# Patch-embedding tower with decayed linear attention, MLP and top-2 expert routing

A Trainium2 kernel in Tile, and a series of changes to it. Each change is traced through the code, then its result is given.

Tokens go through the kernel in blocks of 512, in a loop that is unrolled in Python: one trip works on three consecutive blocks, `back`, `front` and `ahead`, and prepares a fourth, `later`. For each block GpSimd and VectorE form interpolation points in `pts`, TensorE multiplies them by `wino` into `h`, and normalisation, a scanned attention, an MLP and a top-2 router follow. `dispatch` scatters each token's row twice into the DRAM buffer `xreg`, sorted by expert; `account` and `entries` list the 256-row blocks that are full (at the end the part-filled ones too), and `group` loads, multiplies and adds them into `out` in a software pipeline of `loaded`, `turned` and `half`. Tile derives the waits from tile accesses and slot releases, except where `declare_no_dep` and the no-dep groups remove an edge between DMAs that touch different rows.

## The inputs

The reference program's inputs, by name, type and shape:

~~~text
x: float32 [4, 64, 512, 64]
L0_tok_W: float32 [256, 1152]
L0_attn_Wq: float32 [256, 256]
L0_attn_bq: float32 [256]
L0_attn_Wk: float32 [256, 256]
L0_attn_bk: float32 [256]
L0_attn_Wv: float32 [256, 256]
L0_attn_bv: float32 [256]
L0_attn_decay: float32 [256]
L0_attn_ln1_g: float32 [256]
L0_attn_ln1_b: float32 [256]
L0_attn_W1: float32 [1024, 256]
L0_attn_b1: float32 [1024]
L0_attn_W2: float32 [256, 1024]
L0_attn_b2: float32 [256]
L0_attn_ln2_g: float32 [256]
L0_attn_ln2_b: float32 [256]
L0_ffn_router_w: float32 [8, 256]
L0_ffn_w1: float32 [8, 256, 256]
L0_ffn_b1: float32 [8, 256]
L0_ffn_w2: float32 [8, 256, 256]
L0_ffn_b2: float32 [8, 256]
~~~

## The kernel

This version passes the check below.

~~~python
from contextlib import ExitStack
import numpy as np
import concourse.bass as bass
import concourse.tile as tile
from concourse import mybir
from concourse.bass import ds, ts
from concourse.masks import make_identity
from concourse._compat import with_exitstack
F32 = mybir.dt.float32
BF16 = mybir.dt.bfloat16
I32 = mybir.dt.int32
U32 = mybir.dt.uint32
AF = mybir.ActivationFunctionType
ALU = mybir.AluOpType
AX = mybir.AxisListType
SP = mybir.EngineType.SP
PSUM = bass.MemoryType.PSUM
P = 128
PATCH, STRIDE = 16, 8
NF = PATCH // 2 + 1
EPS = 1e-5
TERMS = sorted(list(range(NF)) + [NF + f for f in range(1, NF - 1)], key=lambda r: r % NF % 2)
NT = len(TERMS)
J = STRIDE // 2
BQ, BK, BV, DEC, G1, B1, G2, B2, MB1 = 0, 2, 4, 6, 8, 10, 12, 14, 16
TT = 4
BLK = TT * P
GR = 256
RI = GR // P
PER_BLK = 2 * BLK // GR
NEXP = 8
ROW = 260
C_COEF = 0
C_DIAG = C_COEF + J * NT
C_TID = C_DIAG + P // 2
C_IOTA = C_TID + TT
C_BASE = C_IOTA + NEXP
C_PADT = C_BASE + NEXP
C_N = C_PADT + RI
def sizes(tokens):
    cap = -(-tokens // GR) * GR + GR
    slots = 2 * tokens // GR + NEXP - 1
    return cap, slots
@with_exitstack
def vit_tower_kernel(
    ctx: ExitStack,
    tc: tile.TileContext,
    x: bass.AP,
    cst: bass.AP,
    wtok: bass.AP,
    wqkv: bass.AP,
    vecs: bass.AP,
    w1: bass.AP,
    w2: bass.AP,
    mb2: bass.AP,
    rw: bass.AP,
    ew: bass.AP,
    out: bass.AP,
    PER: int,
    VB: int,
):
    nc = tc.nc
    D = wtok.shape[2]
    H = w1.shape[1]
    E = NEXP
    KD, KH = D // P, H // P
    XC = x.shape[1]
    NBLK = x.shape[0] // P
    TOK = NBLK * BLK
    NQ = P // VB
    CAP, SLOTS = sizes(TOK)
    EW = ew.shape[1]
    LASTB = E * CAP // GR
    const = ctx.enter_context(tc.tile_pool(name="const", bufs=1))
    xpool = ctx.enter_context(tc.tile_pool(name="xp", bufs=2))
    dram = ctx.enter_context(tc.tile_pool(name="dram", bufs=1, space=bass.MemoryType.DRAM))
    xreg = dram.tile([E * CAP + GR, ROW], F32, name="xreg")
    one = ctx.enter_context(tc.tile_pool(name="one", bufs=1))
    two = ctx.enter_context(tc.tile_pool(name="two", bufs=2))
    three = ctx.enter_context(tc.tile_pool(name="three", bufs=3))
    small = ctx.enter_context(tc.tile_pool(name="small", bufs=2))
    p_mm = ctx.enter_context(tc.tile_pool(name="p_mm", bufs=4, space=PSUM))
    p_tm = ctx.enter_context(tc.tile_pool(name="p_tm", bufs=3, space=PSUM))
    p_sm = ctx.enter_context(tc.tile_pool(name="p_sm", bufs=1, space=PSUM))
    ctx_prep = ExitStack()
    prep = ctx_prep.enter_context(tc.tile_pool(name="prep", bufs=1))
    cs_sb = const.tile([P, cst.shape[1]], F32)
    nc.scalar.dma_start(out=cs_sb, in_=cst)
    wino = [const.tile([P, J, D], F32, name=f"wino{i}") for i in range(5)]
    wf = prep.tile([P, NT // 2, D], F32, name="wf")
    for par in range(2):
        cs = slice(par * NT // 4, (par + 1) * NT // 4)
        nc.scalar.dma_start(out=wf[:, cs, :], in_=wtok[:, cs, :])
    dft = prep.tile([P, J, NT // 2, P], F32, name="dft")
    for j in range(J):
        wide = [P, NT, P // 2]
        nc.vector.tensor_tensor(
            dft[:, j].rearrange("q r (h c) -> q (r h) c", h=2),
            cs_sb[:, C_COEF + j * NT : C_COEF + (j + 1) * NT].unsqueeze(2).to_broadcast(wide),
            cs_sb[:, C_DIAG : C_DIAG + P // 2].unsqueeze(1).to_broadcast(wide),
            ALU.mult,
        )
    for j in range(J):
        ps = p_mm.tile([P, 2, D], F32, name="mm")
        for par in range(2):
            for r in range(NT // 4):
                c = par * NT // 4 + r
                nc.tensor.matmul(
                    ps[:, par, :], lhsT=dft[:, j, c, :], rhs=wf[:, c, :], start=r == 0, stop=r == NT // 4 - 1
                )
        nc.scalar.copy(wino[1][:, j, :], ps[:, 0, :])
        nc.scalar.activation(wino[2][:, j, :], ps[:, 1, :], AF.Copy, scale=-1.0 / 3.0)
        half = prep.tile([P, 2, D], F32, name="half")
        nc.vector.tensor_scalar(half, ps, 0.5, None, ALU.mult)
        nc.vector.tensor_tensor(wino[0][:, j, :], half[:, 0, :], half[:, 1, :], ALU.add)
        nc.vector.scalar_tensor_tensor(wino[3][:, j, :], half[:, 1, :], -1.0 / 3.0, half[:, 0, :], ALU.mult, ALU.add)
        nc.vector.tensor_tensor(wino[4][:, j, :], wino[1][:, j, :], ps[:, 1, :], ALU.subtract)
    ctx_prep.close()
    vec = const.tile([P, vecs.shape[1]], F32)
    nc.scalar.dma_start(out=vec, in_=vecs)
    wqkv_sb = const.tile([P, 3, KD, D], F32)
    nc.scalar.dma_start(out=wqkv_sb, in_=wqkv.rearrange("w (k p) d -> p w k d", p=P))
    w1_sb = const.tile([P, KD, H], F32)
    nc.scalar.dma_start(out=w1_sb, in_=w1.rearrange("(k p) h -> p k h", p=P))
    w2_sb = const.tile([P, KH, D], F32)
    nc.scalar.dma_start(out=w2_sb, in_=w2.rearrange("(k p) d -> p k d", p=P))
    rw_sb = const.tile([P, KD, 32], F32)
    nc.gpsimd.memset(rw_sb, 0.0)
    nc.scalar.dma_start(out=rw_sb[:, :, 0:E], in_=rw.rearrange("(k p) e -> p k e", p=P))
    mb2_sb = const.tile([P, D], F32)
    nc.scalar.dma_start(out=mb2_sb, in_=mb2.partition_broadcast(P))
    ident = const.tile([P, P], F32)
    make_identity(nc, ident)
    before = const.tile([P, P], BF16)
    nc.gpsimd.memset(before, 1.0)
    nc.gpsimd.affine_select(
        before, before, pattern=[[1, P]], compare_op=ALU.is_gt, fill=0.0, base=0, channel_multiplier=-1
    )
    every = const.tile([P, P], BF16)
    nc.gpsimd.memset(every, 1.0)
    iota_e = cs_sb[:, C_IOTA : C_IOTA + E]
    starts = cs_sb[:, C_BASE + 1 : C_BASE + E]
    nidx = cs_sb[:, C_N : C_N + SLOTS]
    pad = const.tile([P, RI, ROW], F32)
    nc.gpsimd.memset(pad, 0.0)
    nc.gpsimd.tensor_copy(pad[:, :, D], cs_sb[:, C_PADT : C_PADT + RI])
    nc.gpsimd.memset(pad[:, :, D + 1 : D + 2], -1.0)
    pad_dma = nc.sync.dma_start(out=xreg[E * CAP : E * CAP + GR, :].rearrange("(p i) c -> p i c", i=RI), in_=pad)
    tc.add_to_no_dep_group("scatter", pad_dma.ins)
    nc.sync.dma_start(out=out[TOK : TOK + GR, :].rearrange("(p i) d -> p i d", i=RI), in_=pad[:, :, 0:D])
    tab = const.tile([P, SLOTS], F32)
    nc.vector.memset(tab, 0.0)
    cur = const.tile([P, E], F32, name="cur0")
    nc.vector.tensor_scalar(cur, cs_sb[:, C_BASE : C_BASE + E], float(GR), None, ALU.mult)
    filled = cs_sb[:, C_BASE : C_BASE + E]
    total = const.tile([P, 1], F32, name="total0")
    nc.vector.memset(total, 0.0)
    ones_e = const.tile([P, E], F32)
    nc.vector.memset(ones_e, 1.0)
    many = ctx.enter_context(tc.tile_pool(name="many", bufs=12))
    four = ctx.enter_context(tc.tile_pool(name="four", bufs=4))
    def rsqrt(v, name):
        n = v.shape[1]
        half = small.tile([P, n], I32, name=f"{name}_i")
        nc.vector.tensor_scalar(half, v.bitcast(I32), 1, None, ALU.logical_shift_right)
        yi = small.tile([P, n], I32, name=f"{name}_y")
        nc.vector.tensor_scalar(yi, half, -1.0, float(0x5F3759DF), ALU.mult, ALU.add)
        y = yi.bitcast(F32)
        a = small.tile([P, n], F32, name=f"{name}_a")
        for _ in range(3):
            nc.vector.tensor_tensor(a, y, y, ALU.mult)
            nc.vector.scalar_tensor_tensor(a, a, -0.5, v, ALU.mult, ALU.mult)
            nc.vector.scalar_tensor_tensor(y, a, 1.5, y, ALU.add, ALU.mult)
        return y
    def stats(src, twice=False):
        st = small.tile([P, TT, 6], F32, name="st")
        mv = small.tile([P, TT, 2], F32, name="mv")
        for t in range(TT):
            nc.vector.bn_stats(st[:, t, :], src[:, t, :])
            nc.vector.bn_aggr(mv[:, t, :], st[:, t, :])
        n = 2 if twice else 1
        ve = small.tile([P, n * TT], F32, name=f"ve{n}")
        nc.vector.tensor_scalar(ve[:, 0:TT], mv[:, :, 1], EPS, None, ALU.add)
        if twice:
            nc.vector.tensor_scalar(ve[:, TT:], mv[:, :, 1], 1.0 + EPS, EPS * EPS, ALU.mult, ALU.add)
        return mv, rsqrt(ve, f"rs{n}")
    def normalize(dst, src, mv, r):
        for t in range(TT):
            nc.vector.tensor_scalar(
                dst[:, t, 0:D], src[:, t, :], mv[:, t, 0:1], r[:, t : t + 1], ALU.subtract, ALU.mult
            )
    def to_features(src, natural, g=None, b=None):
        dst = three.tile([P, KD, BLK], F32, name="hT")
        for k in range(KD):
            ps = p_mm.tile([P, BLK], F32, name="mm")
            for t in range(TT):
                nc.tensor.transpose(ps[:, ts(t, P)], src[:, t, ts(k, P)], ident)
            o, i = dst[:, k, :], ps
            if not natural:
                o = o.rearrange("f (p a) -> f a p", a=TT)
                i = ps.rearrange("f (a p) -> f a p", a=TT)
            if g is None:
                nc.scalar.copy(o, i)
            else:
                nc.scalar.activation(
                    o, i, AF.Identity, bias=vec[:, b + k : b + k + 1], scale=vec[:, g + k : g + k + 1]
                )
        return dst
    def feature_mm(w, rhs, m):
        ps = p_mm.tile([P, BLK], F32, name="mm")
        for k in range(KD):
            nc.tensor.matmul(ps, lhsT=w[:, k, ts(m, P)], rhs=rhs[:, k, :], start=k == 0, stop=k == KD - 1)
        return ps
    class Block:
        def __init__(self, k):
            self.k = k
        def points(self):
            xt = xpool.tile([P, XC], F32, name="xt")
            nc.sync.dma_start(out=xt, in_=x[ts(self.k, P), :])
            n0 = J * VB * (NQ + 1)
            first = xt[:, 0:n0].rearrange("q (a n) -> q a n", n=NQ + 1)
            s0, s4 = first[:, :, 0:NQ], first[:, :, 1:]
            rest = xt[:, n0:].rearrange("q (i a n) -> q i a n", i=3, n=NQ)
            s1, s2, s3 = rest[:, 0], rest[:, 1], rest[:, 2]
            self.pts = two.tile([P, 5, J, P], F32, name="pts")
            p = self.pts.rearrange("q w j (v n) -> q w (j v) n", n=NQ)
            u = p[:, 3]
            nc.gpsimd.tensor_tensor(u, s3, s1, ALU.subtract)
            nc.gpsimd.tensor_tensor(p[:, 1], s1, s2, ALU.add)
            nc.gpsimd.tensor_tensor(p[:, 1], p[:, 1], u, ALU.subtract)
            nc.gpsimd.tensor_tensor(p[:, 2], s1, s2, ALU.subtract)
            nc.gpsimd.tensor_tensor(p[:, 0], s0, s2, ALU.subtract)
            nc.gpsimd.tensor_tensor(p[:, 4], s4, s2, ALU.subtract)
        def points2(self):
            p = self.pts
            for i, by in ((2, 3.0), (0, 2.0)):
                nc.vector.scalar_tensor_tensor(p[:, i], p[:, i], by, p[:, 3], ALU.mult, ALU.add)
            nc.vector.scalar_tensor_tensor(p[:, 4], p[:, 3], -2.0, p[:, 4], ALU.mult, ALU.add)
        def tokens(self):
            def product(ps, i):
                for j in range(J):
                    nc.tensor.matmul(
                        ps, lhsT=self.pts[:, i, j, :], rhs=wino[i][:, j, :], start=j == 0, stop=j == J - 1
                    )
            self.h = h = three.tile([P, TT, D], F32, name="h")
            ps = p_tm.tile([P, 2, D], F32, name="tm")
            product(ps[:, 0, :], 1)
            product(ps[:, 1, :], 2)
            m = two.tile([P, D], F32, name="m")
            nc.scalar.copy(m, ps[:, 1, :])
            st = two.tile([P, 2, D], F32, name="st2")
            nc.vector.tensor_tensor(st[:, 0, :], ps[:, 0, :], m, ALU.add)
            nc.vector.tensor_tensor(st[:, 1, :], ps[:, 0, :], m, ALU.subtract)
            ps = p_tm.tile([P, D], F32, name="tm")
            product(ps, 3)
            for i in range(TT):
                nc.vector.scalar_tensor_tensor(h[:, i, :], ps, float(2**i), st[:, i % 2, :], ALU.mult, ALU.add)
            ps = p_tm.tile([P, 2, D], F32, name="tm")
            product(ps[:, 0, :], 0)
            product(ps[:, 1, :], 4)
            ends = h[:, 0 : TT : TT - 1, :]
            nc.vector.tensor_tensor(ends, ps, ends, ALU.add)
        def norm1(self):
            mv, r = stats(self.h, True)
            self.r1 = r[:, 0:TT]
            self.z = two.tile([P, TT, D], F32, name="z")
            normalize(self.z, self.h, mv, r[:, TT:])
            self.shift = small.tile([P, TT], F32, name="shift")
            nc.vector.scalar_tensor_tensor(self.shift, mv[:, :, 0], -1.0, self.r1, ALU.mult, ALU.mult)
        def features1(self):
            self.hT = to_features(self.z, False, G1, B1)
        def qkv(self, carry):
            hT = self.hT
            ks = one.tile([P, KD, BLK], F32, name="ks")
            self.ret = mem = two.tile([P, KD, BLK], F32, name="mem")
            for m in range(KD):
                at = slice(m, m + 1)
                pk = feature_mm(wqkv_sb[:, 1], hT, m)
                nc.scalar.activation(ks[:, m, :], pk, AF.Identity, bias=vec[:, BK + m : BK + m + 1])
                pv = feature_mm(wqkv_sb[:, 2], hT, m)
                nc.vector.scalar_tensor_tensor(
                    ks[:, m, :], pv, vec[:, BV + m : BV + m + 1], ks[:, m, :], ALU.add, ALU.mult
                )
                nc.vector.tensor_tensor_scan(
                    mem[:, m, :],
                    vec[:, DEC + m : DEC + m + 1].to_broadcast([P, BLK]),
                    ks[:, m, :],
                    0.0 if self.k % PER == 0 else carry[:, at],
                    ALU.mult,
                    ALU.add,
                )
                nc.vector.tensor_copy(carry[:, at], mem[:, m, BLK - 1 : BLK])
                pq = feature_mm(wqkv_sb[:, 0], hT, m)
                nc.vector.scalar_tensor_tensor(
                    mem[:, m, :], pq, vec[:, BQ + m : BQ + m + 1], mem[:, m, :], ALU.add, ALU.mult
                )
        def norm2(self):
            h, x1 = self.h, two.tile([P, TT, D], F32, name="z")
            for g in range(2):
                ps = p_tm.tile([P, 2, D], F32, name="tm")
                for a in range(2):
                    for k in range(KD):
                        cols = self.ret[:, k, 2 * g + a : BLK : TT]
                        nc.tensor.transpose(ps[:, a, ts(k, P)], cols, ident)
                for a in range(2):
                    t = 2 * g + a
                    nc.vector.scalar_tensor_tensor(
                        x1[:, t, :], h[:, t, :], self.r1[:, t : t + 1], ps[:, a, :], ALU.mult, ALU.add
                    )
            mv, r = stats(x1)
            for t in range(TT):
                nc.vector.scalar_tensor_tensor(
                    h[:, t, :], x1[:, t, :], self.shift[:, t : t + 1], h[:, t, :], ALU.add, ALU.add
                )
            normalize(x1, x1, mv, r)
            nc.gpsimd.tensor_tensor(h, h, mb2_sb.unsqueeze(1).to_broadcast([P, TT, D]), ALU.add)
            self.z = x1
        def features2(self):
            self.hT = to_features(self.z, True, G2, B2)
        def mlp1(self):
            self.aT = aT = one.tile([P, KH, BLK], F32, name="aT")
            for m in range(KH):
                ps = feature_mm(w1_sb, self.hT, m)
                nc.scalar.activation(aT[:, m, :], ps, AF.Relu, bias=vec[:, MB1 + m : MB1 + m + 1])
        def mlp2(self):
            h, aT = self.h, self.aT
            for t2 in range(TT // 2):
                ps = p_tm.tile([P, 2, D], F32, name="tm")
                for i in range(2):
                    for k in range(KH):
                        nc.tensor.matmul(
                            ps[:, i, :],
                            lhsT=aT[:, k, ts(t2 * 2 + i, P)],
                            rhs=w2_sb[:, k, :],
                            start=k == 0,
                            stop=k == KH - 1,
                        )
                nc.vector.tensor_tensor(h[:, ts(t2, 2), :], ps, h[:, ts(t2, 2), :], ALU.add)
        def norm3(self):
            h = self.h
            self.row = row = two.tile([P, TT, ROW], F32, name="row")
            mv, r = stats(h)
            normalize(row, h, mv, r)
            nc.gpsimd.tensor_tensor(h, h, row[:, :, 0:D], ALU.add)
            dma = nc.sync.dma_start(
                out=out[ts(self.k, BLK), :].rearrange("(p a) d -> p a d", a=TT),
                in_=h,
            )
            tc.declare_no_dep(dma.ins, group="add", reason="no row of these tokens has been dispatched yet")
        def features3(self):
            self.hT = to_features(self.row, True)
        def logits(self):
            tokT = self.hT
            lps = p_sm.tile([P, P], F32, name="sm")
            for k in range(KD):
                for t in range(TT):
                    nc.tensor.matmul(
                        lps[32 * t : 32 * t + 32, :],
                        lhsT=rw_sb[:, k, :],
                        rhs=tokT[:, k, ts(t, P)],
                        start=k == 0,
                        stop=k == KD - 1,
                    )
            lf = one.tile([P, P], F32, name="lf")
            nc.scalar.copy(lf, lps)
            lt = p_sm.tile([P, TT, 32], F32, name="sm")
            nc.tensor.transpose(lt.rearrange("p t e -> p (t e)"), lf, ident)
            self.lg = one.tile([P, TT, E], F32, name="lg")
            nc.vector.tensor_copy(self.lg, lt[:, :, 0:E])
        def route(self):
            lg = self.lg
            mx = one.tile([P, TT, 8], F32, name="mx")
            ix = one.tile([P, TT, 8], U32, name="ix")
            for t in range(TT):
                nc.vector.max(mx[:, t, :], lg[:, t, :])
                nc.vector.max_index(ix[:, t, :], mx[:, t, :], lg[:, t, :])
            ef = one.tile([P, TT, 2], F32, name="ef")
            nc.vector.tensor_copy(ef, ix[:, :, 0:2])
            ex = one.tile([P, TT], F32, name="ex")
            nc.vector.tensor_tensor(ex, mx[:, :, 1], mx[:, :, 0], ALU.subtract)
            nc.scalar.activation(ex, ex, AF.Tanh, scale=0.5)
            wide = [P, TT, 2, E]
            oh = one.tile(wide, BF16, name="oh")
            nc.vector.tensor_tensor(
                oh,
                ef.unsqueeze(3).to_broadcast(wide),
                iota_e.unsqueeze(1).unsqueeze(1).to_broadcast(wide),
                ALU.is_equal,
            )
            ohs = one.tile([P, TT + 1, E], BF16, name="ohs")
            nc.vector.memset(ohs[:, TT, :], 0.0)
            nc.vector.tensor_tensor(ohs[:, 0:TT, :], oh[:, :, 0, :], oh[:, :, 1, :], ALU.add)
            self.picked = ef, ex, oh, ohs
        def dispatch(self):
            nonlocal cur
            row, (ef, ex, oh, ohs) = self.row, self.picked
            wide = [P, TT, 2, E]
            ps = p_sm.tile([P, TT + 1, E], F32, name="sm")
            nc.tensor.matmul(ps, lhsT=before, rhs=ohs, start=True, stop=False)
            for t in range(TT):
                nc.tensor.matmul(
                    ps[:, t + 1 :, :],
                    lhsT=every,
                    rhs=ohs[:, t : t + 1, :].to_broadcast([P, TT - t, E]),
                    start=False,
                    stop=t == TT - 1,
                )
            rows = small.tile([P, TT + 1, E], F32, name="rows")
            nc.vector.tensor_tensor(rows, ps, cur.unsqueeze(1).to_broadcast([P, TT + 1, E]), ALU.add)
            cur = rows[:, TT, :]
            pick = one.tile(wide, F32, name="pick")
            nc.vector.tensor_tensor(pick, oh, rows[:, 0:TT, :].unsqueeze(2).to_broadcast(wide), ALU.mult)
            pf = one.tile([P, TT, 2], F32, name="pf")
            nc.vector.tensor_reduce(pf, pick, AX.X, ALU.add)
            pos = small.tile([P, TT, 2], I32, name="pos")
            nc.vector.tensor_copy(pos, pf)
            nc.vector.tensor_scalar(row[:, :, D + 2], ex, 0.5, 0.5, ALU.mult, ALU.add)
            nc.vector.tensor_scalar(row[:, :, D + 3], ex, -1.0, None, ALU.mult)
            nc.vector.tensor_copy(row[:, :, D + 1], ef[:, :, 0])
            nc.vector.tensor_scalar(row[:, :, D], cs_sb[:, C_TID : C_TID + TT], float(self.k * BLK), None, ALU.add)
            for t in range(TT):
                for i in range(2):
                    dma = nc.gpsimd.indirect_dma_start(
                        out=xreg,
                        out_offset=bass.IndirectOffsetOnAxis(ap=pos[:, t, i : i + 1], axis=0),
                        in_=row[:, t, :],
                        in_offset=None,
                    )
                    tc.declare_no_dep(dma.ins, group="scatter", reason="no row is written twice")
                    tc.declare_no_dep(dma.ins, group="load", reason="a row is read only after it is written")
                    tc.add_to_no_dep_group("scatter", dma.ins)
    def account(lo, hi, past=0.0):
        nonlocal filled, total
        q = small.tile([P, E], F32, name="q")
        nc.vector.tensor_scalar(q, cur, past, 1.0 / GR, ALU.add, ALU.mult)
        nc.vector.tensor_scalar(q, q, -(GR - 1.0) / (2.0 * GR), None, ALU.add)
        nc.vector.tensor_scalar(q, q, 2.0**23, 2.0**23, ALU.add, ALU.subtract)
        new = one.tile([P, E], F32, name="new")
        nc.vector.tensor_tensor(new, q, filled, ALU.subtract)
        upto = one.tile([P, E], F32, name="upto")
        nc.vector.tensor_tensor_scan(upto, ones_e, new, total, ALU.mult, ALU.add)
        first = one.tile([P, E], F32, name="first")
        nc.vector.tensor_tensor(first, upto, new, ALU.subtract)
        w = hi - lo
        wide = [P, w, E]
        def over(a):
            return a.unsqueeze(1).to_broadcast(wide)
        rel = one.tile([P, w, E], F32, name="rel")
        is_in = one.tile([P, w, E], F32, name="is_in")
        nc.vector.tensor_tensor(rel, nidx[:, lo:hi].unsqueeze(2).to_broadcast(wide), over(first), ALU.subtract)
        nc.vector.tensor_tensor(is_in, rel, over(new), ALU.is_lt)
        nc.vector.scalar_tensor_tensor(is_in, rel, 0.0, is_in, ALU.is_ge, ALU.mult)
        nc.vector.tensor_tensor(rel, rel, over(filled), ALU.add)
        nc.vector.scalar_tensor_tensor(rel, rel, -float(LASTB), is_in, ALU.add, ALU.mult)
        found = one.tile([P, w], F32, name="found")
        nc.vector.tensor_reduce(found, rel, AX.X, ALU.add)
        nc.vector.tensor_tensor(tab[:, lo:hi], tab[:, lo:hi], found, ALU.add)
        filled, total = q, upto[:, E - 1 : E]
        keep = small.tile([P, 1], F32, name="keep")
        nc.vector.tensor_copy(keep, total)
        total = keep
    def entries(lo, hi):
        n = hi - lo
        code = one.tile([P, n], F32, name="code")
        nc.vector.tensor_scalar(code, tab[:, lo:hi], float(LASTB), None, ALU.add)
        wide = [P, n, E - 1]
        ge = one.tile(wide, F32, name="ge7")
        nc.vector.tensor_tensor(
            ge, code.unsqueeze(2).to_broadcast(wide), starts.unsqueeze(1).to_broadcast(wide), ALU.is_ge
        )
        ex = small.tile([P, n], F32, name="gexp")
        nc.vector.tensor_reduce(ex, ge, AX.X, ALU.add)
        at = small.tile([P, 2, n], I32, name="at")
        nc.vector.tensor_scalar(at[:, 0, :], code, float(GR), None, ALU.mult)
        nc.vector.tensor_scalar(at[:, 1, :], ex, float(P), None, ALU.mult)
        return [(at, ex, i) for i in range(n)]
    def load_group(entry):
        at, ex, i = entry
        first = nc.values_load(
            at[0:1, 0, i : i + 1],
            engines=[SP],
            min_val=0,
            max_val=E * CAP,
            skip_runtime_bounds_check_because="a row block's number is at most that of the padding's",
        )
        wrow = nc.values_load(
            at[0:1, 1, i : i + 1],
            engines=[SP],
            min_val=0,
            max_val=(E - 1) * P,
            skip_runtime_bounds_check_because="it counts at most E - 1 starts",
        )
        xg = three.tile([P, RI, ROW], F32, name="xg")
        dma = nc.sync.dma_start(out=xg, in_=xreg[ds(first, GR), :].rearrange("(p i) c -> p i c", i=RI))
        tc.add_to_no_dep_group("load", dma.ins)
        wg = four.tile([P, EW], F32, name="wg")
        nc.sync.dma_start(out=wg, in_=ew[ds(wrow, P), :])
        return xg, wg, ex[:, i : i + 1]
    def turn(xg, wg, ex):
        ps = p_mm.tile([P, KD, GR], F32, name="mm")
        for k in range(KD):
            for i in range(RI):
                nc.tensor.transpose(ps[:, k, ts(i, P)], xg[:, i, ts(k, P)], ident)
        xT = two.tile([P, KD, GR], F32, name="xT")
        nc.scalar.copy(xT, ps)
        return xT, xg, wg, ex
    def expert1(xT, xg, wg, ex):
        ps = p_mm.tile([P, KD, GR], F32, name="mm")
        ge = two.tile([P, KD, GR], F32, name="ge")
        for m in range(KD):
            for k in range(KD):
                nc.tensor.matmul(
                    ps[:, m, :], lhsT=wg[:, k * D + m * P : k * D + (m + 1) * P], rhs=xT[:, k, :],
                    start=k == 0, stop=k == KD - 1,
                )
        for m in range(KD):
            c = 5 * D + m
            nc.scalar.activation(ge[:, m, :], ps[:, m, :], AF.Gelu, bias=wg[:, c : c + 1])
        gate = many.tile([P, RI], F32, name="gate")
        nc.vector.scalar_tensor_tensor(gate, xg[:, :, D + 1], ex, xg[:, :, D + 3], ALU.is_equal, ALU.mult)
        nc.vector.tensor_tensor(gate, gate, xg[:, :, D + 2], ALU.add)
        tid = many.tile([P, RI], I32, name="tid")
        nc.vector.tensor_copy(tid, xg[:, :, D])
        return ge, wg, gate, tid
    def expert2(ge, wg, gate, tid):
        ps = p_tm.tile([P, RI, D], F32, name="tm")
        for i in range(RI):
            for k in range(KD):
                nc.tensor.matmul(
                    ps[:, i, :], lhsT=ge[:, k, ts(i, P)], rhs=wg[:, (2 + k) * D : (3 + k) * D],
                    start=k == 0, stop=k == KD - 1,
                )
        y = two.tile([P, RI, D], F32, name="y")
        nc.vector.tensor_tensor(y, ps, wg[:, 4 * D : 5 * D].unsqueeze(1).to_broadcast([P, RI, D]), ALU.add)
        first = None
        for i in range(RI):
            nc.vector.tensor_scalar(y[:, i, :], y[:, i, :], gate[:, i : i + 1], None, ALU.mult)
            dma = nc.gpsimd.indirect_dma_start(
                out=out,
                out_offset=bass.IndirectOffsetOnAxis(ap=tid[:, i : i + 1], axis=0),
                in_=y[:, i, :],
                in_offset=None,
                compute_op=ALU.add,
            )
            if first is not None:
                tc.declare_no_dep(dma.ins, first, reason="an expert has no token twice")
            first = dma.ins
            tc.add_to_no_dep_group("add", dma.ins)
    ready, loaded, turned, half = [], [], [], []
    def load_some():
        while ready and len(loaded) < 2:
            loaded.append(load_group(ready.pop(0)))
    def group():
        for _ in range(PER_BLK // 4):
            work = loaded[:1], turned[:1], half[:1]
            del loaded[:1], turned[:1], half[:1]
            turned.extend(turn(*a) for a in work[0])
            half.extend(expert1(*a) for a in work[1])
            for a in work[2]:
                expert2(*a)
            load_some()
    listed = 0
    carry = const.tile([P, KD], F32, name="carry")
    front = back = None
    ahead = Block(0)
    ahead.points()
    ahead.points2()
    for k in range(-1, NBLK + 1):
        if back:
            back.mlp1()
        if k + 2 < NBLK:
            later = Block(k + 2)
            later.points()
        if front:
            front.features1()
            group()
            front.qkv(carry)
        if k == 0:
            ahead.points2()
        if back:
            back.mlp2()
            back.norm3()
        if front:
            front.norm2()
        if k + 1 < NBLK:
            ahead.tokens()
            ahead.norm1()
        if 0 <= k < NBLK - 2:
            later.points2()
        if back:
            back.features3()
        group()
        if back:
            back.logits()
            back.route()
        if front:
            front.features2()
        group()
        group()
        if back:
            back.dispatch()
            done = back.k + 1
            account(max(0, PER_BLK * (done - 1) - NEXP + 1), PER_BLK * done)
            upto = max(0, PER_BLK * done - NEXP + 1)
            if upto > listed:
                ready += entries(listed, upto)
                listed = upto
        back, front, ahead = front, ahead, later
    while ready or loaded or turned or half:
        load_some()
        group()
    ends = one.tile([P, E], I32, name="ends")
    nc.vector.tensor_copy(ends, cur)
    for e in range(E):
        end = nc.values_load(
            ends[0:1, e : e + 1],
            engines=[SP],
            min_val=0,
            max_val=E * CAP - GR,
            skip_runtime_bounds_check_because="an expert has each token once, and a region one row block more",
        )
        dma = nc.sync.dma_start(out=xreg[ds(end, GR), :].rearrange("(p i) c -> p i c", i=RI), in_=pad)
        tc.declare_no_dep(dma.ins, group="scatter", reason="no row is written twice")
        tc.declare_no_dep(dma.ins, group="load", reason="a row is read only after it is written")
        tc.add_to_no_dep_group("scatter", dma.ins)
    account(PER_BLK * NBLK - NEXP + 1, SLOTS, GR - 1.0)
    ready += entries(listed, SLOTS)
    load_some()
    while ready or loaded or turned or half:
        group()
def _constants(tokens):
    cap, slots = sizes(tokens)
    t = np.arange(PATCH)[:, None]
    f = np.arange(NF)[None, :]
    a = 2 * np.pi * ((t * f) % PATCH) / PATCH
    full = np.concatenate([np.cos(a), -np.sin(a)], axis=1) / np.sqrt(PATCH)
    full = full[:STRIDE, TERMS].reshape(2, J, NT // 2, 2).transpose(3, 1, 2, 0).reshape(2, J * NT)
    coef = np.repeat(full, P // 2, axis=0)
    diag = np.tile(np.eye(P // 2), (2, 1))
    p = np.arange(P)[:, None]
    tid = TT * p + np.arange(TT)[None, :]
    ones = np.ones((P, 1))
    e = np.arange(NEXP)[None, :]
    padt = tokens + RI * p + np.arange(RI)[None, :]
    parts = [coef, diag, tid, ones * e, ones * e * (cap // GR), padt, ones * np.arange(slots)[None, :]]
    return np.concatenate(parts, axis=1).astype(np.float32)
def kernel(**inputs):
    import concourse.bacc as bacc
    from concourse.bass_utils import run_bass_kernel_spmd
    a = {k.removeprefix("L0_"): np.asarray(v) for k, v in inputs.items()}
    def columns(v):
        return v.reshape(-1, P).T
    def by_partition(w):
        e, d, f = w.shape
        return w.reshape(e, d // P, P, f).transpose(0, 2, 1, 3).reshape(e, P, d // P * f)
    vecs = [
        columns(a[f"attn_{n}"])
        for n in ("bq", "bk", "bv", "decay", "ln1_g", "ln1_b", "ln2_g", "ln2_b", "b1")
    ]
    B, C, T, V = a["x"].shape
    VB = BLK // (T // STRIDE)
    xs = a["x"].reshape(B, C, T // STRIDE, 2, J, V // VB, VB).transpose(0, 5, 3, 1, 4, 6, 2)
    edge = a["x"][:, :, T - 1].reshape(B, C, V // VB, VB).transpose(0, 2, 1, 3)
    edge = np.broadcast_to(edge[:, :, None, :, None, :, None], (*xs.shape[:-1], 1))
    rows = B * V // VB * P
    parts = [np.concatenate([xs[..., 0::4], edge], axis=-1), xs[..., 1::4], xs[..., 2::4], xs[..., 3::4]]
    xs = np.concatenate([part.reshape(rows, -1) for part in parts], axis=1)
    D = a["tok_W"].shape[0]
    TOK = B * V * (T // STRIDE)
    E = a["ffn_w1"].shape[0]
    ew = np.concatenate(
        [
            by_partition(a["ffn_w1"]),
            by_partition(a["ffn_w2"]),
            np.broadcast_to(a["ffn_b2"][:, None, :], (E, P, D)),
            a["ffn_b1"].reshape(E, D // P, P).transpose(0, 2, 1),
        ],
        axis=2,
    )
    given = {
        "x": xs,
        "cst": _constants(TOK),
        "wtok": a["tok_W"].T.reshape(2 * NF, C, D)[TERMS].reshape(NT // 2, P, D).transpose(1, 0, 2),
        "wqkv": np.stack([a["attn_Wq"].T, a["attn_Wk"].T, a["attn_Wv"].T]),
        "vecs": np.concatenate(vecs, axis=1),
        "w1": a["attn_W1"].T,
        "w2": a["attn_W2"].T,
        "mb2": a["attn_b2"],
        "rw": a["ffn_router_w"].T,
        "ew": ew.reshape(E * P, -1),
    }
    nc = bacc.Bacc("TRN2", target_bir_lowering=False, num_devices=1)
    arrays, args = {}, []
    for name, v in given.items():
        arrays[f"in_{name}"] = np.ascontiguousarray(v)
        args.append(nc.dram_tensor(f"in_{name}", v.shape, F32, kind="ExternalInput").ap())
    args.append(nc.dram_tensor("out_0", (TOK + GR, D), F32, kind="ExternalOutput").ap())
    with tile.TileContext(nc) as tc:
        vit_tower_kernel(tc, *args, V // VB, VB)
    r = run_bass_kernel_spmd(nc, [arrays], core_ids=[0])
    return r.results[0]["out_0"][:TOK].reshape(B, TOK // B, D)
~~~

## The check

Each version is built for the chip and then run in the instruction-level simulator with its race detector on. The run must end, and the outputs must be finite and agree with the reference within bounds. A version can fail by a data race (a PSUM bank conflict among them), a semaphore race, a deadlock, NaN or inf, wrong values, a read of memory that it has not written, or a refusal by the build. The simulator fills memory that was never written with NaN and refuses most reads of bytes that still belong to an earlier tile. Tile gives a tile its slot at its first write; tiles of one tag take their slots in the order in which the code first writes them, while other ready work may be reordered; a deadlock over slots is found when the kernel is built.

## Change 1, to the kernel above

~~~diff
--- before.py
+++ after.py
@@ -186,9 +186,10 @@
         return mv, rsqrt(ve, f"rs{n}")
     def normalize(dst, src, mv, r):
         for t in range(TT):
-            nc.vector.tensor_scalar(
+            last = nc.vector.tensor_scalar(
                 dst[:, t, 0:D], src[:, t, :], mv[:, t, 0:1], r[:, t : t + 1], ALU.subtract, ALU.mult
             )
+        return last.ins
     def to_features(src, natural, g=None, b=None):
         dst = three.tile([P, KD, BLK], F32, name="hT")
         for k in range(KD):
@@ -214,15 +215,16 @@
     class Block:
         def __init__(self, k):
             self.k = k
-        def points(self):
-            xt = xpool.tile([P, XC], F32, name="xt")
-            nc.sync.dma_start(out=xt, in_=x[ts(self.k, P), :])
+        def points(self, xt=None):
+            if xt is None:
+                xt = xpool.tile([P, XC], F32, name="xt")
+                nc.sync.dma_start(out=xt, in_=x[ts(self.k, P), :])
             n0 = J * VB * (NQ + 1)
             first = xt[:, 0:n0].rearrange("q (a n) -> q a n", n=NQ + 1)
             s0, s4 = first[:, :, 0:NQ], first[:, :, 1:]
             rest = xt[:, n0:].rearrange("q (i a n) -> q i a n", i=3, n=NQ)
             s1, s2, s3 = rest[:, 0], rest[:, 1], rest[:, 2]
-            self.pts = two.tile([P, 5, J, P], F32, name="pts")
+            self.pts = one.tile([P, 5, J, P], F32, name="pts")
             p = self.pts.rearrange("q w j (v n) -> q w (j v) n", n=NQ)
             u = p[:, 3]
             nc.gpsimd.tensor_tensor(u, s3, s1, ALU.subtract)
~~~

The change moves `pts` from the two-slot pool `two` to the one-slot pool `one`, lets `points` take an `xt`, and makes `normalize` return its last instruction. Two things are to be checked: whether the earlier block's `tokens` can finish without anything that waits behind the next block's `points`, and whether `points2` and `tokens` of `Block(1)` use its `pts` before `Block(2)` takes the slot.

In trip `k`, `points` of `Block(k + 2)` is printed before `ahead.tokens()` of `Block(k + 1)`, so its first write, `nc.gpsimd.tensor_tensor(u, s3, s1, ALU.subtract)`, waits for the only slot. `tokens` consists of 20 matmuls, one ScalarE copy and VectorE operations, with no GpSimd instruction. Its `h` is the third slot, last held by `Block(k - 2)`, whose `norm3` is printed in trip `k - 1`. None of this reads the new `pts`. Other ready work passes the waiting write, so `tokens` finishes and releases the slot.

`Block(1)` takes the slot after `tokens` of `Block(0)`. At `k` = 0 the code prints `later.points()` of `Block(2)`, then `ahead.points2()` and `ahead.tokens()` on `Block(1)`. A release depends on all accessors of a tile, so `Block(2)` writes only after both. `points2` needs just `Block(1)`'s own `points`, so no circle forms.

Every call of `points` omits `xt` and loads its own, and the value returned by `normalize` is dropped.

Verdict: it passes the check.

Result: the version passed the check.

## Change 2, to the kernel above

~~~diff
--- before.py
+++ after.py
@@ -27,6 +27,7 @@
 BLK = TT * P
 GR = 256
 RI = GR // P
+HOLD = 5
 PER_BLK = 2 * BLK // GR
 NEXP = 8
 ROW = 260
@@ -146,7 +147,9 @@
     nc.gpsimd.tensor_copy(pad[:, :, D], cs_sb[:, C_PADT : C_PADT + RI])
     nc.gpsimd.memset(pad[:, :, D + 1 : D + 2], -1.0)
     pad_dma = nc.sync.dma_start(out=xreg[E * CAP : E * CAP + GR, :].rearrange("(p i) c -> p i c", i=RI), in_=pad)
-    tc.add_to_no_dep_group("scatter", pad_dma.ins)
+    tc.add_to_no_dep_group("scatter-1", pad_dma.ins)
+    written = mybir.DependencyInfo(mybir.DependencyClass.Sync, mybir.DependencyReason.DATA)
+    scattered = {-1: [pad_dma.ins]}
     nc.sync.dma_start(out=out[TOK : TOK + GR, :].rearrange("(p i) d -> p i d", i=RI), in_=pad[:, :, 0:D])
     tab = const.tile([P, SLOTS], F32)
     nc.vector.memset(tab, 0.0)
@@ -186,9 +189,10 @@
         return mv, rsqrt(ve, f"rs{n}")
     def normalize(dst, src, mv, r):
         for t in range(TT):
-            nc.vector.tensor_scalar(
+            last = nc.vector.tensor_scalar(
                 dst[:, t, 0:D], src[:, t, :], mv[:, t, 0:1], r[:, t : t + 1], ALU.subtract, ALU.mult
             )
+        return last.ins
     def to_features(src, natural, g=None, b=None):
         dst = three.tile([P, KD, BLK], F32, name="hT")
         for k in range(KD):
@@ -264,7 +268,7 @@
             mv, r = stats(self.h, True)
             self.r1 = r[:, 0:TT]
             self.z = two.tile([P, TT, D], F32, name="z")
-            normalize(self.z, self.h, mv, r[:, TT:])
+            self.normed = normalize(self.z, self.h, mv, r[:, TT:])
             self.shift = small.tile([P, TT], F32, name="shift")
             nc.vector.scalar_tensor_tensor(self.shift, mv[:, :, 0], -1.0, self.r1, ALU.mult, ALU.mult)
         def features1(self):
@@ -426,9 +430,11 @@
                         in_=row[:, t, :],
                         in_offset=None,
                     )
-                    tc.declare_no_dep(dma.ins, group="scatter", reason="no row is written twice")
+                    for j in range(-1, self.k + 1):
+                        tc.declare_no_dep(dma.ins, group=f"scatter{j}", reason="no row is written twice")
                     tc.declare_no_dep(dma.ins, group="load", reason="a row is read only after it is written")
-                    tc.add_to_no_dep_group("scatter", dma.ins)
+                    tc.add_to_no_dep_group(f"scatter{self.k}", dma.ins)
+                    scattered.setdefault(self.k, []).append(dma.ins)
     def account(lo, hi, past=0.0):
         nonlocal filled, total
         q = small.tile([P, E], F32, name="q")
@@ -459,7 +465,7 @@
         keep = small.tile([P, 1], F32, name="keep")
         nc.vector.tensor_copy(keep, total)
         total = keep
-    def entries(lo, hi):
+    def entries(lo, hi, k):
         n = hi - lo
         code = one.tile([P, n], F32, name="code")
         nc.vector.tensor_scalar(code, tab[:, lo:hi], float(LASTB), None, ALU.add)
@@ -548,7 +554,7 @@
             tc.add_to_no_dep_group("add", dma.ins)
     ready, loaded, turned, half = [], [], [], []
     def load_some():
-        while ready and len(loaded) < 2:
+        while len(ready) > hold and len(loaded) < 2:
             loaded.append(load_group(ready.pop(0)))
     def group():
         for _ in range(PER_BLK // 4):
@@ -559,7 +565,7 @@
             for a in work[2]:
                 expert2(*a)
             load_some()
-    listed = 0
+    listed, hold = 0, HOLD
     carry = const.tile([P, KD], F32, name="carry")
     front = back = None
     ahead = Block(0)
@@ -575,8 +581,6 @@
             front.features1()
             group()
             front.qkv(carry)
-        if k == 0:
-            ahead.points2()
         if back:
             back.mlp2()
             back.norm3()
@@ -585,8 +589,12 @@
         if k + 1 < NBLK:
             ahead.tokens()
             ahead.norm1()
-        if 0 <= k < NBLK - 2:
-            later.points2()
+        if k + 2 < NBLK:
+            with tc.issue_after(ahead.normed):
+                later.points2()
+        if k >= NBLK - 1:
+            hold = 0
+            group()
         if back:
             back.features3()
         group()
@@ -597,18 +605,17 @@
             front.features2()
         group()
         group()
+        if k >= NBLK - 1:
+            group()
         if back:
             back.dispatch()
             done = back.k + 1
             account(max(0, PER_BLK * (done - 1) - NEXP + 1), PER_BLK * done)
             upto = max(0, PER_BLK * done - NEXP + 1)
             if upto > listed:
-                ready += entries(listed, upto)
+                ready += entries(listed, upto, back.k)
                 listed = upto
         back, front, ahead = front, ahead, later
-    while ready or loaded or turned or half:
-        load_some()
-        group()
     ends = one.tile([P, E], I32, name="ends")
     nc.vector.tensor_copy(ends, cur)
     for e in range(E):
@@ -620,11 +627,13 @@
             skip_runtime_bounds_check_because="an expert has each token once, and a region one row block more",
         )
         dma = nc.sync.dma_start(out=xreg[ds(end, GR), :].rearrange("(p i) c -> p i c", i=RI), in_=pad)
-        tc.declare_no_dep(dma.ins, group="scatter", reason="no row is written twice")
+        for j in range(-1, NBLK + 1):
+            tc.declare_no_dep(dma.ins, group=f"scatter{j}", reason="no row is written twice")
         tc.declare_no_dep(dma.ins, group="load", reason="a row is read only after it is written")
-        tc.add_to_no_dep_group("scatter", dma.ins)
+        tc.add_to_no_dep_group(f"scatter{NBLK}", dma.ins)
+        scattered.setdefault(NBLK, []).append(dma.ins)
     account(PER_BLK * NBLK - NEXP + 1, SLOTS, GR - 1.0)
-    ready += entries(listed, SLOTS)
+    ready += entries(listed, SLOTS, NBLK)
     load_some()
     while ready or loaded or turned or half:
         group()
~~~

The change splits the group `scatter` by block, holds back up to `HOLD` entries in `ready`, issues `later.points2()` after `ahead.normed`, and replaces the draining loop by extra `group()` calls. Two things are to be checked: whether the held entries' `at` and `gexp` can be released in time for later `entries` calls, and whether each load from `xreg` still follows the scatters that wrote its rows.

`entries` yields one entry at `done` = 2 and four per block after that. With `hold` = 5, `ready` holds 9 after a call in the steady trips: one entry of tile X, four of Y, four of Z. `small` has two slots, so Z's `at` and `gexp` wait for X's. The next trip's first `group()` loads X's last entry, the second turns it, and the third runs `expert1`, the last reader of `gexp`. This path uses nothing of Z, whose entries are popped after Y's. In the last two trips and at the 14-entry call, the new tile waits for one whose entries are all loaded. Each release is reached.

A load only joins the group `load` and declares nothing, so it keeps its dependency on every earlier write of `xreg`. A scatter drops only edges to groups up to its own block and to `load`. Its rows start at `cur`, while listed row blocks are full and lie below it.

`later.points2()` now runs for every `k + 2 < NBLK`, -1 included, so `Block(1)` gets it before `tokens`, and `issue_after` names an earlier instruction.

Verdict: it passes the check.

Result: the version passed the check.

## Change 3, on top of change 2

~~~diff
--- before.py
+++ after.py
@@ -474,14 +474,14 @@
         nc.vector.tensor_tensor(
             ge, code.unsqueeze(2).to_broadcast(wide), starts.unsqueeze(1).to_broadcast(wide), ALU.is_ge
         )
-        ex = small.tile([P, n], F32, name="gexp")
+        ex = four.tile([P, n], F32, name="gexp")
         nc.vector.tensor_reduce(ex, ge, AX.X, ALU.add)
-        at = small.tile([P, 2, n], I32, name="at")
+        at = four.tile([P, 2, n], I32, name="at")
         nc.vector.tensor_scalar(at[:, 0, :], code, float(GR), None, ALU.mult)
         nc.vector.tensor_scalar(at[:, 1, :], ex, float(P), None, ALU.mult)
-        return [(at, ex, i) for i in range(n)]
+        return [(at, ex, i, k) for i in range(n)]
     def load_group(entry):
-        at, ex, i = entry
+        at, ex, i, k = entry
         first = nc.values_load(
             at[0:1, 0, i : i + 1],
             engines=[SP],
@@ -498,6 +498,11 @@
         )
         xg = three.tile([P, RI, ROW], F32, name="xg")
         dma = nc.sync.dma_start(out=xg, in_=xreg[ds(first, GR), :].rearrange("(p i) c -> p i c", i=RI))
+        for j in range(k + 1, NBLK + 1):
+            tc.declare_no_dep(dma.ins, group=f"scatter{j}", reason="it wrote none of the row blocks listed before")
+        for j in range(-1, k + 1):
+            for ins in scattered[j]:
+                tc.add_manual_dep(dma.ins, ins.name, written, reason="it may have written a row of the row block")
         tc.add_to_no_dep_group("load", dma.ins)
         wg = four.tile([P, EW], F32, name="wg")
         nc.sync.dma_start(out=wg, in_=ew[ds(wrow, P), :])
~~~

The change moves `gexp` and `at` to `four`, declares each `xg` load independent of later blocks' scatters, and adds manual dependencies on the scatters up to its block. Two things are to be checked: whether the lists in `scattered` hold every DMA that can write a row of the loaded row block, and whether four slots of `at` and `gexp` cover all entries still waiting in `ready`.

Three lines write `xreg`: `pad_dma`, the eight `indirect_dma_start` calls of a `dispatch`, and the eight DMAs of the closing loop over `ends`. They go into `scattered` under -1, the block's number and `NBLK`. `entries` runs after `back.dispatch()` with `back.k`, or after the closing loop with `NBLK`, so every key from -1 to `k` exists at a load, and `add_manual_dep` puts a `Sync` edge on each DMA in those lists. `account` lists a row block of an expert once `cur` has reached its end, and later rows start at `cur`; its last call also lists part-filled ones, but their `k` is `NBLK`, with no group above. Groups above `k` thus write none of its rows, and the dropped edges protect nothing.

`ready` reaches 9 after a call in the steady trips: one entry of tile X, four of Y, four of Z. The entries in `loaded` and `turned` are X's too, so three tiles of `gexp` are live. In the last two trips and at the 14-entry call there are at most three. A new tile takes the slot of the tile four earlier, whose last `expert1` is printed before, so four slots suffice.

Verdict: it passes the check.

Result: the version passed the check.
